# A change to a kernel

A Trainium2 kernel in raw Bass. Each change is traced through the code before it is run; then its result is given, and at the end why.

## The inputs

From the reference program:

~~~python
kernel_name = 'mk_gps_d2_gnn_r64_a6e6fc'
~~~

The reference program's inputs, by name, type and shape:

~~~text
x: float32 [1024, 512]
src: int32 [16384]
dst: int32 [16384]
edge_weight: float32 [16384]
L0_gnn_weight: float32 [512, 512]
L0_mix_ln1_g: float32 [2, 512]
L0_mix_ln1_b: float32 [2, 512]
L0_mix_ln2_g: float32 [2, 512]
L0_mix_ln2_b: float32 [2, 512]
L0_mix_Wq: float32 [2, 512, 512]
L0_mix_bq: float32 [2, 512]
L0_mix_Wk: float32 [2, 512, 512]
L0_mix_bk: float32 [2, 512]
L0_mix_Wv: float32 [2, 512, 512]
L0_mix_bv: float32 [2, 512]
L0_mix_Wo: float32 [2, 512, 512]
L0_mix_bo: float32 [2, 512]
L0_mix_proj: float32 [2, 256, 64]
L0_mix_W1: float32 [2, 512, 2048]
L0_mix_b1: float32 [2, 2048]
L0_mix_W2: float32 [2, 2048, 512]
L0_mix_b2: float32 [2, 512]
L0_ffn_wg: float32 [512, 8]
L0_ffn_bg: float32 [8]
L0_ffn_w1: float32 [8, 512, 1024]
L0_ffn_w3: float32 [8, 512, 1024]
L0_ffn_w2: float32 [8, 1024, 512]
L1_gnn_fc_w: float32 [512, 512]
L1_gnn_fc_b: float32 [512]
L1_gnn_w1_1: float32 [512, 512]
L1_gnn_w2_1: float32 [512, 512]
L1_gnn_b_1: float32 [512]
L1_gnn_w1_2: float32 [512, 512]
L1_gnn_w2_2: float32 [512, 512]
L1_gnn_b_2: float32 [512]
L1_mix_W_v: float32 [512, 512]
L1_mix_W_theta: float32 [512, 512]
L1_ffn_Wa: float32 [3, 160, 160]
L1_ffn_ba: float32 [3, 160]
L1_ffn_Ws: float32 [3, 160, 160]
L1_ffn_bs: float32 [3, 160]
~~~

## The kernel

This version passes the check below. Parts that the changes do not touch are left out, as marked.

~~~python
from contextlib import ExitStack
import math
import numpy as np
import concourse.bass as bass
from concourse import mybir
F32 = mybir.dt.float32
F32R = mybir.dt.float32r
I32 = mybir.dt.int32
U32 = mybir.dt.uint32
ALU = mybir.AluOpType
ACT = mybir.ActivationFunctionType
AX_X = mybir.AxisListType.X
P = 128
N = 1024
D = 512
NT = N // P
NK = D // P
HALF = 512
NE = 16384
# ... lines 20 to 26 stand in the diff
MLP = 4
EXPERTS, EF = 8, 1024
FB = EF // D
VISITS = 15
CHUNKS = 23
PAIRS = 8
RING = 4
DEPTH = 2
# ... lines 35 to 54 left out
    order = []
# ... lines 56 to 62 left out
BLOCK_AT = {key: b for b, key in enumerate(STREAM)}
ON_DVE = [b < 3 or b % 3 == 0 for b in range(len(STREAM))]
LO_COUNT = [sum(1 for c in range(b + 1) if ON_DVE[c] == ON_DVE[b]) for b in range(len(STREAM))]
def job_plan():
    stages = [("xn_T", 8, "AD"), ("gnn_w_T", 4, "AD"), ("par_T", 1, "D"), ("hg", 4, "A"), ("y_T0", 8, "AD"), ("hg", 4, "A"),
              ("edge_T", 1, "D"), ("proj0", 1, "A")]
    for l in range(DEPTH):
# ... lines 70 to 81 left out
        stages += [(f"wo{l}", 3, "D"), (f"o_T{l}", 4, "AD"), (f"wo{l}", 3, "D"), (f"y2_T{l}", 4, "AD"), (f"wo{l}", 2, "D"),
                   (f"up{l}.0", 2, "A"), (f"y2_T{l}", 4, "AD"), (f"up{l}.0", 6, "A"), (f"down{l}.0", 8, "D")]
        for fb in range(1, MLP):
            stages.append((f"up{l}.{fb}", 8, "A"))
            if fb + 1 < MLP or l + 1 == DEPTH:
                stages.append((f"down{l}.{fb}", 8, "D"))
# ... lines 88 to 119 left out
    for name, count, engines in stages:
# ... lines 121 to 128 left out
JOB, JOB_AT, WHO, ACTS, DONES = job_plan()
# ... lines 130 to 134 left out
def gps_network(nc, a, out):
# ... lines 136 to 142 left out
    table_w = nc.dram_tensor("table_w", (TABLE + P, 1), F32, kind="Internal").ap()
    table_c = nc.dram_tensor("table_c", (TABLE + P, 1), F32, kind="Internal").ap()
    slots_x = nc.dram_tensor("slots_x", (CHUNKS * P, D), F32, kind="Internal").ap()
    slots_y = nc.dram_tensor("slots_y", (CHUNKS * P, D), F32, kind="Internal").ap()
# ... lines 147 to 155 left out
        for fb in range(MLP):
# ... lines 157 to 175 left out
        for fb in range(MLP):
# ... lines 177 to 188 left out
    raw_no, split_no, split_count = {}, {}, 0
    for i, b in enumerate(blocks):
        raw_no[b.name] = i
# ... lines 192 to 194 left out
    with ExitStack() as ctx:
# ... lines 196 to 211 left out
        op_a = place("op_a", [P, 2, 4096], F32R, at_a)
# ... lines 213 to 223 left out
        G = place("G", [P, NT, D], F32, at_g)
# ... lines 225 to 230 left out
        zero = place("zero", [P, 2048], F32, at_v)
# ... lines 232 to 246 left out
        order = place("order", [P, P], F32, at_o)
# ... lines 248 to 254 left out
        colv = place("colv", [P, DEPTH, 40])
# ... lines 256 to 289 left out
        over = place("over", [P, EXPERTS, EXPERTS], F32, at_v + 2752)
# ... lines 291 to 333 left out
        job_act = sem("job_act")
        job_done = sem("job_done")
        raw_full = [sem("raw_full0"), sem("raw_full1")]
        squared = sem("squared")
# ... lines 338 to 357 left out
        trash_zeroed = sem("trash_zeroed")
        key_stored = sem("key_stored")
        edge_loaded = sem("edge_loaded")
        zeroed = sem("zeroed")
# ... lines 362 to 373 left out
        slots_zeroed = sem("slots_zeroed")
# ... lines 375 to 396 left out
        ROWS = ["bv0", "bo0", "b20", "bv1", "bo1", "b21", "fc_b", "b_1", "b_2"]
# ... lines 398 to 402 left out
        row_at = {name: i for i, name in enumerate(ROWS)}
# ... lines 404 to 407 left out
        def raw_wait(eng, name):
            r = raw_no[name]
            eng.wait_ge(raw_full[r % 2], 16 * (r // 2 + 1))
        @block.sync
        def _(sp):
            for t in range(NT):
                sp.dma_start(X[:, t, :], x_in[t * P:(t + 1) * P, :]).then_inc(x_loaded, 16)
            def free_raw(r):
                b = blocks[r - 2]
                if b.kind in ("slot", "operand"):
                    sp.wait_ge(lo_done, split_no[b.name] + 1)
                elif b.kind in ("transpose", "counted"):
                    sp.wait_ge(job_full, b.last_job + 1 if b.kind == "transpose" else JOB["deg"] + 1)
                elif b.kind == "added":
                    sp.wait_ge(raw_added, 1 + int(b.name[1]))
            def load(r):
                b = blocks[r]
                if b.kind == "counted":
                    if b.name in ("deg2", "deg3"):
                        sp.wait_ge(deg_read, int(b.name[3]) - 1)
                    else:
                        free_raw(r)
                elif r >= 2 and blocks[r - 2].name in ("deg2", "deg3"):
                    sp.wait_ge(job_full, JOB["deg"] + 1)
                elif r >= 2:
                    free_raw(r)
                if b.name == "hg0":
                    sp.wait_ge(hg_stored, 16 * NT)
                if b.name == "adj0":
                    for s in added:
                        sp.wait_ge(s, 16 * EC)
                n = b.source.shape[1]
# ... lines 440 to 446 stand in the diff
                if b >= 2:
                    sp.wait_ge(edge_row_free, b - 1)
                at = slice(b * EB * P, (b + 1) * EB * P)
                sp.dma_start(key_row[:, b % 2, :, :].rearrange("p c j -> p (c j)"), key_dram[at].partition_broadcast(P))\
                    .then_inc(edge_row[b % 2], 16)
                sp.dma_start(w_row[:, b % 2, :, :].rearrange("p c j -> p (c j)"), a["edge_weight"][at].partition_broadcast(P))\
                    .then_inc(edge_row[b % 2], 16)
            first_l1 = raw_no["deg0"]
            store_at = raw_no["gnn_w"] + 3
            for r in range(first_l1):
                load(r)
                if r == store_at:
                    for t in range(NT):
                        sp.wait_ge(job_act, ACTS[JOB_AT["hg", t]])
                        sp.dma_start(hg_dram[t * P:(t + 1) * P, :], hg[:, t, :]).then_inc(hg_stored, 16)
                    for b in range(EARLY_BATCHES):
# ... lines 463 to 470 stand in the diff
                n, at = visit_tiles(v), visit_chunk(v) * P
                sp.dma_start(x_slot[:, v % 2, 0:n, :], slots_x[at:at + n * P, :].rearrange("(t p) d -> p t d", p=P))\
                    .then_inc(x_slot_loaded[v % 2], 16)
            sp.wait_ge(experts_ready, 1)
            for name in ("adj2", "adj3"):
                sp.wait_ge(lo_done, split_no[name] + 1)
            expert = {}
            for b, (v, which, fb) in enumerate(STREAM):
                if v not in expert:
                    c = visit_column(v)
                    expert[v] = sp.value_load(expert_of[0:1, c:c + 1], min_val=0, max_val=EXPERTS - 1)
                if b == RING:
                    sp.wait_ge(scattered_x, 16 * 2 * NT)
# ... lines 484 to 492 left out
                if b >= RING:
                    lo_wait(sp, b - RING)
                sp.dma_start(ring_raw[b % RING].rearrange("p (k n) -> p k n", k=NK), src).then_inc(block_loaded[b % RING], 16)
            for b in range(len(STREAM) - RING, len(STREAM)):
                lo_wait(sp, b)
            for r in range(first_l1, len(blocks)):
                load(r)
            sp.wait_ge(out_ready, 1)
            for t in range(NT):
                sp.dma_start(out[t * P:(t + 1) * P, :], X[:, t, :]).then_inc(out_stored, 16)
            sp.wait_ge(out_stored, 16 * NT)
        @block.tensor
        def _(pe):
            def bank(n):
                return PS[:, n % BANKS, :]
            def open_job(n):
                if n >= BANKS and "D" in WHO[n - BANKS]:
                    pe.wait_ge(job_done, DONES[n - BANKS])
                elif n >= BANKS:
                    pe.wait_ge(job_act, ACTS[n - BANKS])
            def evacuated(stage, count):
                n = JOB_AT[stage, count - 1]
                if "D" in WHO[n]:
                    pe.wait_ge(job_done, DONES[n])
                else:
                    pe.wait_ge(job_act, ACTS[n])
# ... lines 519 to 524 left out
            def feature_job(n, act, s, m, c):
                open_job(n)
                for k in range(NK):
                    w = slice(k * D + m * P, k * D + m * P + P)
                    t = slice(k * N + c * HALF, k * N + c * HALF + HALF)
# ... lines 530 to 541 left out
            def table_job(n, act, s, half):
                open_job(n)
                for r in range(NT):
                    w = slice(r * 256 + half * P, r * 256 + half * P + P)
                    x = slice(r * D, (r + 1) * D)
# ... lines 547 to 553 left out
            def weight_transpose(stage, name):
                raw_wait(pe, name)
                rb = raw_no[name] % 2
# ... lines 557 to 562 left out
            def half_transposes(stage, src, c):
                for j in range(NK):
                    transpose_job(JOB_AT[stage, 4 * c + j], src, c, j)
# ... lines 566 to 577 left out
            for t in range(4):
                token_job(JOB["hg"] + t, op_a, slot_of["gnn_w"] % SLOTS, t)
            all_transposes("y_T0", G, ln_ready, 3)
            for t in range(4, NT):
                token_job(JOB_AT["hg", t], op_a, slot_of["gnn_w"] % SLOTS, t)
# ... lines 583 to 596 left out
            for l in range(DEPTH):
                for i, (x, w) in enumerate((("q", "wq"), ("k", "wk"))):
                    w_wait(f"{w}{l}")
                    for j in range(8):
                        if i == 0 and l and j == 2:
                            pe.wait_ge(ln_ready, 4 + 4 * l)
                            half_transposes(f"y_T{l}", G, 1)
                        if i == 0 and j % 4 == 0:
# ... lines 605 to 613 stand in the diff
                                           head_sel[:, :], start=True, stop=True)
                    mm.then_inc(job_full, 1)
                w_wait(f"wv{l}")
                for t in range(NT):
                    token_job(JOB[f"v{l}"] + t, op_b, slot_of[f"wv{l}"] % SLOTS, t)
# ... lines 619 to 677 left out
                w_wait(f"wo{l}")
# ... lines 679 to 690 left out
                for fb in range(MLP):
                    w_wait(f"up{l}.{fb}")
# ... lines 693 to 701 left out
                    w_wait(f"down{l}.{fb}")
                    for t in range(NT):
                        if t % 4 == 0:
                            pe.wait_ge(hidden, 8 * (MLP * l + fb) + 4 + t)
# ... lines 706 to 861 left out
            for g in range(2):
# ... lines 863 to 873 left out
                for t in range(NT):
# ... lines 875 to 877 left out
                    token_mms(n, op_a, slot_of[f"gw2.{g}"] % SLOTS, t, False, True).then_inc(job_full, 1)
# ... lines 879 to 935 left out
        def _(act):
            def bank(n):
                return PS[:, n % BANKS, :]
            def ask_row(name, after_job):
                if after_job is not None:
                    act.wait_ge(job_done, DONES[after_job])
                act.dma_start(rowv[:, row_at[name] % 3, :], row_src[name].partition_broadcast(P)).then_inc(row_loaded[row_at[name] % 3], 16)
            def split_hi(name):
                s = slot_of[name]
                if s >= SLOTS:
                    act.wait_ge(job_full, slot_last_job[slot_order[s - SLOTS]] + 1)
                if name == "wk0":
                    act.wait_ge(hg_stored, 16 * NT)
                if name.startswith("gw"):
                    act.wait_ge(scaled, 2 * int(name[4]) + int(name[2]))
                raw_wait(act, name)
                act.activation(W[:, s % SLOTS, 0, :], raw[:, raw_no[name] % 2, :], ACT.Copy).then_inc(hi_done, 1)
# ... lines 953 to 958 left out
            def hi_half(stage, op, c, gb=None, own=False):
                for j in range(NK):
                    n = JOB_AT[stage, 4 * c + j]
                    act.wait_ge(job_full, n + 1)
                    dst = op[:, 0, j * N + c * HALF:j * N + (c + 1) * HALF]
                    if gb is None:
                        act.activation(dst, bank(n), ACT.Copy).then_inc(job_act, 1)
                        continue
                    if own and j % 2:
                        if c:
                            act.wait_ge(job_done, DONES[JOB_AT[stage, j]])
                        act.activation(tmp[:, j, :], bank(n), ACT.Identity, scale=gb[0][:, j:j + 1], bias=gb[1][:, j:j + 1])
                    act.activation(dst, bank(n), ACT.Identity, scale=gb[0][:, j:j + 1], bias=gb[1][:, j:j + 1]).then_inc(job_act, 1)
# ... lines 972 to 974 left out
            def hi_slot(stage, name):
# ... lines 976 to 978 left out
                for k in range(NK):
                    n = JOB[stage] + k
                    act.wait_ge(job_full, n + 1)
                    act.activation(W[:, s % SLOTS, 0, k * D:(k + 1) * D], bank(n), ACT.Copy).then_inc(job_act, 1)
# ... lines 983 to 991 left out
            hi_transposed("xn_T", op_a)
            hi_slot("gnn_w_T", "gnn_w")
            for i in range(3):
                ask_row(ROWS[i], None)
            for c in range(2):
                ln_sqrt(3 + c, c)
            def hg_out(first):
                for t in range(first, first + 4):
                    n = JOB_AT["hg", t]
                    act.wait_ge(job_full, n + 1)
                    act.activation(hg[:, t, :], bank(n), ACT.Copy).then_inc(job_act, 1)
            def projection_out(l):
# ... lines 1004 to 1006 left out
                act.activation(proj[DH:P, 1, :], bank(n)[DH:P, 0:NBF], ACT.Copy, scale=NORMALIZER).then_inc(job_act, 1)
            ln_gb = lambda l, first: (colv[:, l, first:first + 4], colv[:, l, first + 4:first + 8])
# ... lines 1009 to 1011 left out
            split_hi("wq0")
            hg_out(4)
            projection_out(0)
            split_hi("wk0")
            for l in range(DEPTH):
                for i, (x, dst) in enumerate((("q", q_T), ("k", k_T))):
                    for j in range(8):
                        n = JOB_AT[f"{x}{l}", j]
                        m, c = j % 4, j // 4
                        if i == 0 and l and j == 2:
                            hi_half(f"y_T{l}", op_b, 1, ln_gb(l, 0), True)
                        act.wait_ge(job_full, n + 1)
                        act.activation(dst[:, m, c * HALF:(c + 1) * HALF], bank(n), ACT.Identity,
# ... lines 1025 to 1037 stand in the diff
                for hp in range(HEADS // 2):
                    s = f"{l}.{hp}"
                    for t in range(NT):
                        n = JOB["kd" + s] + t
                        act.wait_ge(job_full, n + 1)
                        act.activation(kd[:, :, t, :], bank(n).rearrange("p (h m) -> p h m", h=2), ACT.Copy).then_inc(job_act, 1)
# ... lines 1044 to 1050 left out
                    for h in range(2):
                        act.activation(kd[:, h, :, :], kd[:, h, :, :], ACT.Exp, bias=nkmax[:, h:h + 1]).then_inc(kexp_done, 1)
# ... lines 1053 to 1056 left out
                    act.activation(csum[:, :, :].rearrange("p h d -> p (h d)"), bank(n)[:, 0:2 * VW], ACT.Copy).then_inc(job_act, 1)
                for c in range(2):
                    hi_half(f"o_T{l}", op_a, c)
                split_hi(f"down{l}.0")
# ... lines 1061 to 1063 left out
                for fb in range(MLP):
                    for j in range(8):
                        n = JOB_AT[f"up{l}.{fb}", j]
                        m = fb * 4 + j % 4
# ... lines 1068 to 1074 stand in the diff
                        split_hi(f"down{l}.{fb + 1}")
                if l + 1 < DEPTH:
                    split_hi(f"wq{l + 1}")
                    projection_out(l + 1)
                    for i in range(3):
                        ask_row(ROWS[3 * (l + 1) + i], JOB_AT[f"down{l}.1", 7])
                    ln_sqrt(7 + 4 * l, 0)
                    hi_half(f"y_T{l + 1}", op_b, 0, ln_gb(l + 1, 0), True)
                    ln_sqrt(8 + 4 * l, 1)
            LN1 = 4 * DEPTH + 3
            for h in range(2):
                act.wait_ge(job_full, JOB_AT["up1.3", 7] + 1)
                raw_wait(act, f"hg{h}")
                act.activation(op_b[:, 0, h * BLK:(h + 1) * BLK], raw[:, raw_no[f"hg{h}"] % 2, :], ACT.Copy).then_inc(hi_done, 1)
            for q in range(4):
                split_hi(f"adj{q}")
            for i in range(3):
                ask_row(ROWS[6 + i], JOB_AT["down1.1", 7])
            ln_sqrt(LN1, 0)
            hi_half("xt_T", op_a, 0)
            ln_sqrt(LN1 + 1, 1)
            hi_half("xt_T", op_a, 1)
# ... lines 1097 to 1108 left out
            def block_to_hi(b):
# ... lines 1110 to 1115 left out
                else:
                    act.wait_ge(job_full, JOB_AT["gnn", 7] + 1)
                act.wait_ge(block_loaded[b % RING], 16 * (b // RING + 1))
                act.activation(ring_w[b % RING][:, 0, :], ring_raw[b % RING], ACT.Copy).then_inc(block_hi, 1)
            def x_hi(v):
                for i in range(visit_tiles(v)):
                    n = JOB[f"xT{v}"] + i
                    act.wait_ge(job_full, n + 1)
                    act.activation(x_op[:, v % 2, i, 0, :], bank(n), ACT.Copy).then_inc(job_act, 1)
            def gelu_half(v, fb):
                for i in range(visit_tiles(v)):
                    n = JOB[f"g{fb}.{v}"] + i
                    act.wait_ge(job_full, n + 1)
                    act.activation(h_tok[:, v % 2, i, fb * D:(fb + 1) * D], bank(n), ACT.Gelu).then_inc(job_act, 1)
                block_to_hi(BLOCK_AT[v, "w1", fb] + RING)
            def h_hi(v):
                for i in range(visit_tiles(v)):
                    for j in range(FB):
                        n = JOB[f"hT{v}"] + FB * i + j
                        act.wait_ge(job_full, n + 1)
                        act.activation(h_op[:, i, 0, j * D:(j + 1) * D], bank(n), ACT.Copy).then_inc(job_act, 1)
            def y_out(v):
# ... lines 1138 to 1141 left out
                for i in range(k):
                    n = JOB[f"down_e{v}"] + i
                    act.wait_ge(job_full, n + 1)
                    act.activation(y_slot[:, v % 2, i, :], bank(n), ACT.Copy).then_inc(job_act, 1)
                block_to_hi(BLOCK_AT[v, "w2", 1] + RING)
                act.wait_ge(job_act, ACTS[JOB[f"down_e{v}"] + k - 1])
# ... lines 1148 to 1173 left out
            for t in range(NT):
                n = JOB["xwv"] + t
                act.wait_ge(job_full, n + 1)
                act.activation(xwv[:, t, :], bank(n), ACT.Copy).then_inc(job_act, 1)
            hi_slot("wth_T", "l1_wth")
            for t in range(NT):
                n = JOB["theta"] + t
                act.wait_ge(job_full, n + 1)
                act.activation(theta[:, t, :], bank(n), ACT.Copy).then_inc(job_act, 1)
# ... lines 1183 to 1185 left out
            act.activation(mean_row[:, :], bank(n), ACT.Copy, scale=1.0 / N).then_inc(job_act, 1)
# ... lines 1187 to 1192 left out
            act.activation(w0_T[:, :], bank(n)[0:12, 0:3 * P], ACT.Copy).then_inc(job_act, 1)
            for i, (at, cols) in enumerate(((0, 4 * P), (4 * P, 3 * P + 12))):
                n = JOB["w1_T"] + i
                act.wait_ge(job_full, n + 1)
                act.activation(w1_T[:, 0, at:at + cols], bank(n)[:, 0:cols], ACT.Copy).then_inc(job_act, 1)
# ... lines 1198 to 1211 left out
            def relu(stage, i, layer):
                for m in range(3):
                    n = JOB[f"{stage}{i}"] + m
                    act.wait_ge(job_full, n + 1)
                    act.activation(h_full[:, layer, i % 2, m, :], bank(n), ACT.Relu, bias=b_hid[:, layer, m:m + 1]).then_inc(job_act, 1)
# ... lines 1217 to 1222 left out
        def _(dve):
            def bank(n):
                return PS[:, n % BANKS, :]
            count = [0]
            def link(ins, loop=0):
                count[0] += 1
                ins.then_inc(dchain, 1)
                dve.wait_ge(dchain, count[0] + loop)
# ... lines 1231 to 1255 left out
            def lo_half(stage, op, c, gb=None, own=False):
                for j in range(NK):
                    n = JOB_AT[stage, 4 * c + j]
                    at = slice(j * N + c * HALF, j * N + (c + 1) * HALF)
                    dve.wait_ge(job_act, ACTS[n])
# ... lines 1261 to 1269 left out
            def lo_slot(stage, name):
                s = slot_of[name] % SLOTS
                for k in range(NK):
                    n = JOB[stage] + k
                    at = slice(k * D, (k + 1) * D)
                    dve.wait_ge(job_act, ACTS[n])
# ... lines 1276 to 1278 left out
            def edge_batch(b):
                dve.wait_ge(edge_row[b % 2], 32 * (b // 2 + 1))
                for q in range(EB):
                    mine = keycols[:, 0, b * EB + q:b * EB + q + 1]
                    dve.scalar_tensor_tensor(out=picked[:, 0, q, :], in0=key_row[:, b % 2, q, :], scalar=mine, in1=w_row[:, b % 2, q, :],
                                             op0=ALU.is_equal, op1=ALU.mult)
                    ins = dve.scalar_tensor_tensor(out=picked[:, 1, q, :], in0=key_row[:, b % 2, q, :], scalar=mine, in1=order[:, :],
                                                   op0=ALU.is_equal, op1=ALU.mult)
                ins.then_inc(edge_row_free, 1)
                dve.wait_ge(edge_row_free, b + 1)
                link(dve.tensor_reduce(edge_add[:, :, b * EB:(b + 1) * EB], picked[:, :, :, :], AX_X, ALU.add))
                if b % (EG // EB) < EG // EB - 1:
                    return
                cs = slice((b + 1) * EB - EG, (b + 1) * EB)
                link(dve.tensor_scalar(batch[:, 0, :], edge_add[:, 1, cs], 2.0 * P, None, ALU.is_lt))
                for i in range(2):
                    ins = dve.scalar_tensor_tensor(out=batch[:, 1 + i, :], in0=keycols[:, i, cs], scalar=trash[:, :],
                                                   in1=batch[:, 0, :], op0=ALU.subtract, op1=ALU.mult)
                link(ins)
                for i in range(2):
                    ins = dve.tensor_scalar(edge_ix[:, i, cs], batch[:, 1 + i, :], trash[:, :], None, ALU.add)
                ins.then_inc(edge_ready, 1)
# ... lines 1301 to 1304 left out
            lo_transposed("xn_T", op_a)
# ... lines 1306 to 1308 left out
            dve.tensor_copy(colv[:, :, :].rearrange("p l c -> p (l c)"), bank(n)[:, 0:2 * 40]).then_inc(job_done, 1)
# ... lines 1310 to 1315 left out
            for i in range(2):
                ins = dve.scalar_tensor_tensor(out=edge_f[:, 2 + i, :], in0=edge_f[:, 1 - i, :], scalar=float(N),
# ... lines 1318 to 1320 left out
            ln_gb = lambda l, first: (colv[:, l, first:first + 4], colv[:, l, first + 4:first + 8])
            for c in range(2):
                lo_half("y_T0", op_b, c, ln_gb(0, 0))
            for l in range(DEPTH):
# ... lines 1325 to 1329 left out
                for i, (x, src) in enumerate((("q", q_T), ("k", k_T))):
                    for j in range(8):
                        n = JOB_AT[f"{x}{l}", j]
                        at = src[:, j % 4, (j // 4) * HALF:(j // 4 + 1) * HALF]
                        dve.wait_ge(job_act, ACTS[n])
# ... lines 1335 to 1342 stand in the diff
                link(ins)
                row_wait(f"bv{l}")
                if l == 0:
                    dve.wait_ge(key_stored, 16)
                for t in range(NT):
                    n = JOB[f"v{l}"] + t
                    dve.wait_ge(job_full, n + 1)
                    if t == 0:
                        dve.wait_ge(job_act, ACTS[JOB[f"dk{l}"]])
                    link(dve.tensor_tensor(G[:, t, :], bank(n), rowv[:, row_at[f"bv{l}"] % 3, :], ALU.add))
                    dve.tensor_tensor(V[:, t, :, 0:DH], G[:, t, :].rearrange("p (h d) -> p h d", h=HEADS),
                                      dexp[:, 1, t, :].unsqueeze(2).to_broadcast([P, HEADS, DH]), ALU.mult)
                    dve.tensor_copy(V[:, t, :, DH], dexp[:, 1, t, :]).then_inc(job_done, 1)
                for hp in range(HEADS // 2):
                    s = f"{l}.{hp}"
                    for t in range(NT):
                        n = JOB["kd" + s] + t
                        dve.wait_ge(job_act, ACTS[n])
# ... lines 1361 to 1364 left out
                    for t in range(NT):
# ... lines 1366 to 1371 left out
                        dve.tensor_tensor(G[:, t, :].rearrange("p (h m) -> p h m", h=2), bank(n).rearrange("p (h m) -> p h m", h=2),
                                          nqmax[:, t, :].unsqueeze(2).to_broadcast([P, 2, NBF]), ALU.add).then_inc(job_done, 1)
# ... lines 1374 to 1380 left out
                    def normalise(t):
# ... lines 1382 to 1389 left out
                        dve.tensor_tensor(o_tok[:, t, hp * P:(hp + 1) * P].rearrange("p (h d) -> p h d", h=2), num[:, t % 2, :, 0:DH],
                                          rden[:, t % 2, :].unsqueeze(2).to_broadcast([P, 2, DH]), ALU.mult).then_inc(job_done, 1)
# ... lines 1392 to 1395 left out
                    for h in range(2):
                        ins = dve.tensor_tensor(ctx_sb[:, 2 * h:2 * h + 2, :], bank(n)[:, 2 * h * VW:2 * (h + 1) * VW].rearrange("p (m d) -> p m d", m=2),
                                                vsum[:, 2 * hp + h, :].unsqueeze(1).to_broadcast([P, 2, VW]), ALU.add)
                    ins.then_inc(job_done, 1)
                    dve.wait_ge(job_act, ACTS[JOB["csum" + s]])
# ... lines 1401 to 1404 left out
                    if hp == HEADS // 2 - 1:
                        lo_half(f"o_T{l}", op_a, 0)
                    for t in range(4, NT):
                        normalise(t)
                for t in range(NT):
                    if t == 3:
                        lo_half(f"o_T{l}", op_a, 1)
# ... lines 1412 to 1415 left out
                    n = JOB_AT[f"wo{l}", t]
# ... lines 1417 to 1421 left out
                lo_half(f"y2_T{l}", op_b, 1, ln_gb(l, 16), True)
                for fb in range(MLP):
                    for j in range(8):
                        n = JOB_AT[f"up{l}.{fb}", j]
# ... lines 1426 to 1435 stand in the diff
                            dve.tensor_tensor(X[:, 4 * h:4 * h + 4, :].rearrange("p t n -> p (t n)"),
# ... lines 1437 to 1443 stand in the diff
                        link(ins)
                    last = fb + 1 == MLP and l + 1 < DEPTH
                    for t in range(NT):
                        if last and t == 4:
                            half_norm(7 + 4 * l, 0, G)
                        elif last and t == 6:
                            lo_half(f"y_T{l + 1}", op_b, 0, ln_gb(l + 1, 0), True)
                        n = JOB_AT[f"down{l}.{fb}", t]
                        dve.wait_ge(job_full, n + 1)
                        dve.tensor_tensor(X[:, t, :], X[:, t, :], bank(n), ALU.add).then_inc(job_done, 1)
# ... lines 1454 to 1461 stand in the diff
            LN1 = 4 * DEPTH + 3
            dve.wait_ge(gate_loaded, 32)
            link(dve.tensor_copy(wg[:, 0, :, :], wg_raw[:, :, :]))
            dve.tensor_tensor(wg[:, 1, :, :], wg_raw[:, :, :], wg[:, 0, :, :].bitcast(F32), ALU.subtract).then_inc(wg_ready, 1)
            for t in range(NT):
                if t == 4:
                    half_norm(LN1, 0, G)
                elif t == 6:
                    lo_half("xt_T", op_a, 0)
                n = JOB_AT["gnn", t]
# ... lines 1472 to 1476 left out
            lo_half("xt_T", op_a, 1)
            n = JOB["gate"]
            bc = lambda ap: ap.unsqueeze(2).to_broadcast([P, NT, EXPERTS])
            be = lambda ap: ap.unsqueeze(1).to_broadcast([P, NT, EXPERTS])
            sc, ex1, ex2, oh1, oh2, wk = (g8[:, i, :, :] for i in (0, 2, 3, 4, 5, 1))
# ... lines 1482 to 1487 left out
            dve.tensor_tensor(wk, sc, bc(m1), ALU.subtract).then_inc(copied, 1)
            dve.wait_ge(achain, 1)
            link(dve.tensor_reduce(s1, wk, AX_X, ALU.add))
            link(dve.reciprocal(r, s1))
            link(dve.tensor_tensor(sc, wk, bc(r), ALU.mult))
# ... lines 1493 to 1499 left out
            link(dve.scalar_tensor_tensor(out=wk, in0=oh1, scalar=-4.0, in1=sc, op0=ALU.mult, op1=ALU.add))
            link(dve.tensor_reduce(m2, wk, AX_X, ALU.max))
            first_of(oh2, wk, m2)
# ... lines 1503 to 1508 left out
            row8 = lambda ap: ap.unsqueeze(1).to_broadcast([P, NT, EXPERTS])
# ... lines 1510 to 1512 left out
            link(dve.tensor_tensor(over[:, :, :], ranks[:, NT, :].unsqueeze(2).to_broadcast([P, EXPERTS, EXPERTS]),
# ... lines 1514 to 1517 left out
            link(dve.tensor_tensor(spread[:, :, :, :], halves[:, :, :].unsqueeze(2).to_broadcast([P, 2, EXPERTS + 1, EXPERTS]),
                                   before_e[:, :, :].unsqueeze(1).to_broadcast([P, 2, EXPERTS + 1, EXPERTS]), ALU.mult))
# ... lines 1520 to 1574 left out
            def x_lo(v):
                for i in range(visit_tiles(v)):
                    n = JOB[f"xT{v}"] + i
                    dve.wait_ge(job_act, ACTS[n])
                    dve.tensor_tensor(x_op[:, v % 2, i, 1, :], bank(n), x_op[:, v % 2, i, 0, :].bitcast(F32), ALU.subtract)\
                       .then_inc(job_done, 1)
            def h_lo(v):
                for i in range(visit_tiles(v)):
                    for j in range(FB):
                        n = JOB[f"hT{v}"] + FB * i + j
                        at = slice(j * D, (j + 1) * D)
                        dve.wait_ge(job_act, ACTS[n])
                        dve.tensor_tensor(h_op[:, i, 1, at], bank(n), h_op[:, i, 0, at].bitcast(F32), ALU.subtract).then_inc(job_done, 1)
            def gated(v, fb):
                for i in range(visit_tiles(v)):
                    n = JOB[f"u{fb}.{v}"] + i
                    at = slice(fb * D, (fb + 1) * D)
                    dve.wait_ge(job_act, ACTS[JOB[f"g{fb}.{v}"] + i])
# ... lines 1593 to 1629 left out
            for t in range(NT):
                n = JOB["xkv"] + t
                dve.wait_ge(job_full, n + 1)
                if t == 0:
                    dve.wait_ge(job_act, ACTS[JOB["mean"]])
# ... lines 1635 to 1657 left out
            for i, (at, cols) in enumerate(((0, 4 * P), (4 * P, 3 * P + 12))):
                n = JOB["w1_T"] + i
                dve.wait_ge(job_act, ACTS[n])
# ... lines 1661 to 1710 left out
            for j in range(4):
                n = JOB["u_T"] + j
                dve.wait_ge(job_full, n + 1)
                dve.tensor_copy(u_T[:, j // 2, (j % 2) * HALF:(j % 2 + 1) * HALF], bank(n)[0:12, :]).then_inc(job_done, 1)
            def alu_split(layer, i):
                n = JOB[f"alu_mid{i}" if layer else f"alu_in{i}"]
                for s in range(2):
                    dve.wait_ge(job_act, ACTS[n + s])
# ... lines 1719 to 1722 left out
            for i in range(STEPS + 2):
# ... lines 1724 to 1727 left out
                if i > 1:
# ... lines 1729 to 1731 left out
                    dve.tensor_copy(y_T[GE_LO * pos:GE_LO * pos + 4, c * HALF:(c + 1) * HALF], bank(n)[0:4, :]).then_inc(job_done, 1)
# ... lines 1733 to 1757 left out
            for pos in range(2):
                ins = dve.tensor_tensor(onehot[:, pos, :, :], onehot[:, pos, :, :],
                                        masks[:, 5, :].unsqueeze(2).to_broadcast([P, NT, 16]), ALU.mult)
            link(ins)
            link(dve.tensor_scalar(masks[:, 0, :], yo[:, 0, 1, :, 1], 0.5, None, ALU.is_gt))
            for pos in range(2):
                at = slice(OUT_LO + 16 * pos, OUT_LO + 16 * pos + 16)
# ... lines 1765 to 1770 left out
        def _(pool):
            count = [0]
            def link(ins):
                count[0] += 1
                ins.then_inc(pchain, 1)
                pool.wait_ge(pchain, count[0])
            def lo(name):
                r = raw_no[name]
# ... lines 1779 to 1792 left out
            pool.memset(vsum[:, :, DH:VW], KERNEL_EPS * N)
# ... lines 1794 to 1808 left out
            link(pool.memset(zero[:, :], 0.0))
# ... lines 1810 to 1812 left out
            for i, name in enumerate(("src", "dst")):
# ... lines 1814 to 1817 left out
                    pool.dma_start(proj_nat[:, i, h, :], a["L0_mix_proj"][0][i * P:(i + 1) * P, :]).then_inc(proj_loaded, 16)
            pool.wait_ge(raw_full[0], 16)
            pool.wait_ge(raw_full[1], 16)
            for tb in (table_w, table_c):
# ... lines 1822 to 1827 stand in the diff
            pool.dma_start(key_dram.rearrange("(c p) -> c p", p=P), edge_f[:, 2, :]).then_inc(key_stored, 16)
            pool.dma_start(wg_raw[:, :, :], a["L0_ffn_wg"].rearrange("(k p) e -> p k e", p=P)).then_inc(gate_loaded, 16)
            def projection(l):
                if l:
# ... lines 1832 to 1835 left out
            scattered = [0]
            def scatter(n):
                for _ in range(n):
                    c = scattered[0]
# ... lines 1840 to 1846 stand in the diff
                        if c:
                            pool.wait_ge(added[i], 16 * c)
                        pool.indirect_dma_start(out=tb, out_offset=bass.IndirectOffsetOnAxis(ap=edge_ix[:, i, c:c + 1].bitcast(U32), axis=0),
                                                in_=edge_add[:, i, c:c + 1], in_offset=None, compute_op=ALU.add).then_inc(added[i], 16)
                    scattered[0] += 1
# ... lines 1852 to 1884 stand in the diff
                    pool.indirect_dma_start(out=slots_x, out_offset=bass.IndirectOffsetOnAxis(ap=slot_ix[:, c, t:t + 1].bitcast(U32), axis=0),
                                            in_=G[:, t, :], in_offset=None).then_inc(scattered_x, 16)
            for b in range(len(STREAM)):
                if not ON_DVE[b]:
# ... lines 1889 to 1893 left out
            for t in range(NT):
                for c in range(2):
                    pool.indirect_dma_start(out=y_got[:, 2 * t + c, :], out_offset=None, in_=slots_y,
                                            in_offset=bass.IndirectOffsetOnAxis(ap=slot_ix[:, c, t:t + 1].bitcast(U32), axis=0))\
                        .then_inc(gathered[t], 16)
            def gcn_scale(g, which):
# ... lines 1900 to 1902 left out
                r = raw_no[name]
# ... lines 1904 to 1907 left out
                for k in range(NK):
                    at = slice(k * D + k * P, k * D + (k + 1) * P)
# ... lines 1910 to 1913 left out
            for tile in (w1_a, w1_r, w2_n):
                ins = pool.memset(tile[(slice(None),) * len(tile.shape)], 0.0)
            link(ins)
            for p, (w, b) in enumerate((("L1_ffn_Wa", "L1_ffn_ba"), ("L1_ffn_Ws", "L1_ffn_bs"))):
                at = p * GE_LO
                with nc.allow_non_contiguous_dma(reason="a few hundred numbers"):
                    for i, col in enumerate((0, 35)):
# ... lines 1921 to 1926 left out
                    for twice in (0, 2 * GE_LO):
                        rest = slice(twice + at, twice + at + GE_LO)
# ... lines 1929 to 1949 left out
            def rest_split(layer, i):
# ... lines 1951 to 1953 left out
                pool.wait_ge(job_act, ACTS[n])
# ... lines 1955 to 1977 left out
~~~

## The check

Each version is built for the chip and then run in the instruction-level simulator with its race detector on. The run must end, and the outputs must be finite and agree with the reference within bounds. A version can fail by a data race, a semaphore race, a deadlock, NaN or inf, wrong values, a read of memory that it has not written, or a refusal by the build. The simulator fills memory that was never written with NaN and refuses most reads of bytes that still belong to an earlier tile.

## Change 1, to the kernel above

~~~diff
--- before.py
+++ after.py
@@ -20,7 +20,9 @@
 EC = NE // P
 EB = 4
 EG = 16
-EARLY_BATCHES = 8
+EARLY_BATCHES = 4
+MLP_BATCHES = 6
+LATE_BATCH = 25
 TABLE = N * N
 HEADS, DH, NBF = 8, 64, 256
 VW = DH + 1
@@ -440,7 +442,7 @@
                 sp.dma_start(raw[:, r % 2, :].rearrange("p (k n) -> p k n", k=n), b.source).then_inc(raw_full[r % 2], 16)
             def edge_rows(b):
                 if b == 0:
-                    sp.wait_ge(zeroed, 128)
+                    sp.wait_ge(zeroed, 144)
                     sp.wait_ge(key_stored, 16)
                 if b == EARLY_BATCHES:
                     sp.wait_ge(job_full, JOB_AT["o_b0.3", 0])
@@ -463,8 +465,11 @@
                         edge_rows(b)
                 for fb in range(MLP):
                     if r == raw_no[f"down0.{fb}"] + 2:
-                        for b in range(EARLY_BATCHES + 7 * fb, min(EARLY_BATCHES + 7 * fb + 7, EC // EB)):
+                        for b in range(EARLY_BATCHES + MLP_BATCHES * fb, min(EARLY_BATCHES + MLP_BATCHES * (fb + 1), LATE_BATCH)):
                             edge_rows(b)
+                if r == raw_no["wv1"]:
+                    for b in range(LATE_BATCH, EC // EB):
+                        edge_rows(b)
             def load_x_slots(v):
                 if v >= 2:
                     sp.wait_ge(job_full, JOB[f"xT{v - 2}"] + visit_tiles(v - 2))
@@ -605,9 +610,10 @@
                             evacuated(f"y_T{l}", 4 if j == 0 else 8)
                         feature_job(JOB_AT[f"{x}{l}", j], op_b, slot_of[f"{w}{l}"] % SLOTS, j % 4, j // 4)
                     n = JOB[f"d{x}{l}"]
-                    pe.wait_ge(squared, 16 * l + 8 * i + 8)
                     open_job(n)
                     for t in range(NT):
+                        if t % 4 == 0:
+                            pe.wait_ge(squared, 16 * l + 8 * i + 4 + t)
                         for m in range(NK):
                             at = slice((t % 4) * P, (t % 4 + 1) * P)
                             mm = pe.matmul(bank(n)[:, t * HEADS + 2 * m:t * HEADS + 2 * m + 2], G[:, 4 * (t // 4) + m, at],
@@ -1025,13 +1031,19 @@
                                        bias=colv[:, l, 8 + 4 * i + m:9 + 4 * i + m]).then_inc(job_act, 1)
                         if i == 0 and l and j == 2:
                             split_hi(f"wk{l}")
-                        if j == 3:
-                            split_hi(f"wv{l}" if i == 0 else f"wo{l}")
+                        if i == 0 and j == 3:
+                            split_hi(f"wv{l}")
                     n = JOB[f"d{x}{l}"]
                     act.wait_ge(job_full, n + 1)
                     act.activation(dexp[:, i, :, :].rearrange("p t h -> p (t h)"), bank(n)[:, 0:NT * HEADS], ACT.Exp,
                                    scale=-1.0).then_inc(job_act, 1)
+                split_hi(f"wo{l}")
                 split_hi(f"up{l}.0")
+                if l == 0:
+                    act.wait_ge(zeroed, 144)
+                    act.dma_start(slots_x.rearrange("(c a p) d -> c a (p d)", c=CHUNKS, a=16),
+                                  slots_y[0:P, :].rearrange("(a p) d -> a (p d)", a=16).unsqueeze(0).to_broadcast([CHUNKS, 16, P // 16 * D]))\
+                        .then_inc(slots_zeroed, 16)
                 n = JOB[f"vsum{l}"]
                 act.wait_ge(job_full, n + 1)
                 act.activation(vsum[:, :, 0:DH], bank(n).rearrange("p (h d) -> p h d", h=HEADS), ACT.Copy).then_inc(job_act, 1)
@@ -1068,7 +1080,9 @@
                         if fb == 0 and j == 2:
                             hi_half(f"y2_T{l}", op_b, 1, ln_gb(l, 16), True)
                         act.wait_ge(job_full, n + 1)
-                        act.activation(G[:, j, :], bank(n), ACT.Gelu, bias=colv[:, l, 24 + m:25 + m]).then_inc(job_act, 1)
+                        at = slice(j % 4 * N + j // 4 * HALF, j % 4 * N + (j // 4 + 1) * HALF)
+                        act.activation(G[:, j, :], bank(n), ACT.Gelu, bias=colv[:, l, 24 + m:25 + m])
+                        act.activation(op_a[:, 0, at], bank(n), ACT.Gelu, bias=colv[:, l, 24 + m:25 + m]).then_inc(job_act, 1)
                         if j == 3 and fb + 1 < MLP:
                             split_hi(f"up{l}.{fb + 1}")
                     if fb + 1 < MLP:
@@ -1335,8 +1349,10 @@
                         if i == 1 and j == 0:
                             dve.wait_ge(job_full, JOB[f"dq{l}"] + 1)
                         dve.tensor_tensor(G[:, j, :], at, at, ALU.mult).then_inc(squared, 1)
-                        if l == 0 and j % 2:
-                            edge_batch(4 * i + j // 2)
+                        if l == 0 and i == 1 and j % 2:
+                            edge_batch(j // 2)
+                        if l == 1 and j % 2 and 8 * i + j > 1:
+                            edge_batch(LATE_BATCH - 1 + 4 * i + j // 2)
                 row_wait(f"bo{l}")
                 for t in range(NT):
                     ins = dve.tensor_tensor(X[:, t, :], X[:, t, :], rowv[:, row_at[f"bo{l}"] % 3, :], ALU.add)
@@ -1426,10 +1442,9 @@
                         m, c = j % 4, j // 4
                         at = slice(m * N + c * HALF, m * N + (c + 1) * HALF)
                         dve.wait_ge(job_act, ACTS[n])
-                        link(dve.tensor_copy(op_a[:, 0, at], G[:, j, :]))
                         dve.tensor_tensor(op_a[:, 1, at], G[:, j, :], op_a[:, 0, at].bitcast(F32), ALU.subtract).then_inc(hidden, 1)
                         if l == 0 and j % 2 and j < 7:
-                            edge_batch(EARLY_BATCHES + 7 * fb + j // 2)
+                            edge_batch(EARLY_BATCHES + MLP_BATCHES * fb + j // 2)
                         if l + 1 == DEPTH and fb == 0 and j % 4 == 3:
                             h = j // 4
                             raw_wait(dve, f"x{h}")
@@ -1437,7 +1452,7 @@
                                               X[:, 4 * h:4 * h + 4, :].rearrange("p t n -> p (t n)"),
                                               raw[:, raw_no[f"x{h}"] % 2, :], ALU.add).then_inc(raw_added, 1)
                             dve.wait_ge(raw_added, h + 1)
-                    if fb == 1:
+                    if fb == (MLP - 1 if l == 0 else 1):
                         row_wait(f"b2{l}")
                         for t in range(NT):
                             ins = dve.tensor_tensor(X[:, t, :], X[:, t, :], rowv[:, row_at[f"b2{l}"] % 3, :], ALU.add)
@@ -1454,8 +1469,8 @@
                         if last:
                             dve.wait_ge(job_done, DONES[n])
                             row_stats(t)
-                        if l == 0 and t % 2 and not last:
-                            edge_batch(EARLY_BATCHES + 7 * fb + 3 + t // 2)
+                        if l == 0 and t % 2 and t < 7 and not last:
+                            edge_batch(EARLY_BATCHES + MLP_BATCHES * fb + 3 + t // 2)
                     if last:
                         half_norm(8 + 4 * l, 1, G)
                         lo_half(f"y_T{l + 1}", op_b, 1, ln_gb(l + 1, 0), True)
@@ -1822,6 +1837,7 @@
                 for h in range(4):
                     pool.dma_start(tb[h * (TABLE // 4):(h + 1) * (TABLE // 4), :].rearrange("(p n) o -> p (n o)", p=P), zero[:, :])\
                         .then_inc(zeroed, 16)
+            pool.dma_start(slots_y[0:P, :], zero[:, 0:D]).then_inc(zeroed, 16)
             for tb in (table_w, table_c):
                 pool.dma_start(tb[TABLE:TABLE + P, :], zero[:, 0:1]).then_inc(trash_zeroed, 16)
             pool.wait_ge(keys_ready, 1)
@@ -1840,7 +1856,8 @@
                     if c == EC:
                         return
                     if c == 0:
-                        pool.wait_ge(slots_zeroed, 32)
+                        pool.wait_ge(zeroed, 144)
+                        pool.wait_ge(trash_zeroed, 32)
                     if c % EG == 0:
                         pool.wait_ge(edge_ready, c // EG + 1)
                     for i, tb in enumerate((table_w, table_c)):
@@ -1852,33 +1869,27 @@
             for l in range(DEPTH):
                 for name in ("wq", "wk", "wv", "wo"):
                     lo(f"{name}{l}")
-                    if name == "wk" and l == 0:
-                        pool.wait_ge(zeroed, 128)
-                        pool.wait_ge(trash_zeroed, 32)
-                        for i, tb in enumerate((table_w, table_c)):
-                            n = CHUNKS * P // 2
-                            pool.dma_start(slots_x[i * n:(i + 1) * n, :].rearrange("(a b) d -> a (b d)", a=P // 2),
-                                           tb[0:n * D, :].rearrange("(a b) o -> a (b o)", a=P // 2)).then_inc(slots_zeroed, 16)
                     if l and name != "wq":
-                        scatter(5)
+                        scatter(6)
                 lo(f"up{l}.0")
                 for hp in range(HEADS // 2):
                     pool.wait_ge(kmax_ready, 4 * l + hp + 1)
                     pool.partition_all_reduce(kmaxp[:, 1, :], kmaxp[:, 0, :], P, bass.bass_isa.ReduceOp.max).then_inc(kmax_all, 1)
-                    scatter(7)
+                    scatter(8 if l else 4)
                 lo(f"down{l}.0")
                 if l + 1 < DEPTH:
                     projection(l + 1)
                 for fb in range(MLP):
-                    for name in ("up", "down"):
+                    for i, name in enumerate(("up", "down")):
                         if fb + 1 < MLP:
                             lo(f"{name}{l}.{fb + 1}")
-                        scatter(4)
+                        scatter(3 if l else (0, 4, 6, 6, 6, 6, 6, 6)[2 * fb + i])
             scatter(EC)
             for h in range(2):
                 lo(f"hg{h}")
             for q in range(4):
                 lo(f"adj{q}")
+            pool.wait_ge(slots_zeroed, 16)
             pool.wait_ge(slots_ready, 1)
             for t in range(NT):
                 for c in range(2):
~~~

### Trace

1. Hunks in order.
   - Constants: EARLY_BATCHES 4, MLP_BATCHES 6, LATE_BATCH 25.
   - `zeroed` is waited for at 144.
   - SP edge row loads are redistributed, with a late group after `wv1`.
   - PE waits on `squared` in two halves.
   - ACT: `split_hi(wo)` moves after the k jobs, and a new ACT DMA fills `slots_x` from `slots_y`.
   - ACT writes GELU twice, to `G` and to `op_a[:,0]`. DVE loses its copy.
   - DVE edge batches are renumbered. The `b20` row add moves from fb 1 to fb 3.
   - Pool: new `slots_y` zero DMA. The block that waited for `zeroed`/`trash_zeroed` and filled `slots_x` goes. `trash_zeroed` moves into `scatter`, scatter counts change, and `slots_zeroed` is waited for at 16.

2. Batch numbering. EC is 128, so there are 32 batches.
   - Layer 0, i=1, j=1,3,5,7 gives 0..3.
   - MLP: fb 0 gives 4,5,6 in up and 7,8,9 in down at t=1,3,5. fb 1 gives 10..15 and fb 2 gives 16..21. fb 3 gives 22,23,24 only, since `last` is true.
   - Layer 1: q at j=3,5,7 gives 25,26,27, and k gives 28..31.
   - SP loads 0..3, 4..9, 10..15, 16..21, 22..24, 25..31. The sets agree.

3. Can SP block a weight that the batches need? Before `wo1`, `edge_rows(31)` waits for `edge_row_free` 30, that is batch 29 at k1 j=3. That needs `wq1` and `wk1`, loaded before `wv1`. ACT asks for `wo1` only after all the k jobs. In layer 0, `edge_rows(3)` waits for batch 1 at k0 j=3, the same point at which the old batch 5 stood. There is no cycle in the printed lines.

4. Scatter counts. Four of 4 give 16, the tuple sums to 40, giving 56, three of 6 give 74, four of 8 give 106, and eight of 3 reach the cap of 128.
   - c=16 needs batch 7 (down0.0 t=1), after `lo(down0.1)`.
   - c=32 needs batch 11 (up0.1 j=3).
   - c=48 needs batch 15.
   - c=64 needs batch 19 (down0.2 t=1), and Pool is then past layer 0.
   - c=96 needs batch 27 and falls in the layer 1 head-pair loop.
   - c=112 needs batch 31, also before it.
   No deadlock.

5. PE squares. At t=0 the wait is 16l+8i+4, and matmuls t 0..3 read `G[:, 0..3]`, the first four products. At t=4 it is +8 for G 4..7. The k products start after `dq` is full. This closes.

6. Double GELU. Could ACT overwrite `op_a[:,0]` while PE still reads it for the previous down? ACT first waits for `job_full` of up fb+1, which PE issues after down fb, and matmuls complete in order. DVE's read of the old hi half precedes `hidden`, which that down waited for. The increment is on the second activation, and the Trainium skill (TensorE page) calls ScalarE's queue strict FIFO, so `G` is written too. This closes. Both outputs take the same input and bias, so the lo half stays correct.

7. Zero fills. Eight table quarters plus `slots_y` make nine DMAs, 144. The `slots_y` source is 128 by 512. For `slots_x`, each of 23 chunks has 16 rows of 8*512 elements, and the source broadcasts 16 rows of 4096, so the shapes agree. ACT waits for 144 before reading. Pool waits for `slots_zeroed` 16 before its indirect writes. This closes.

8. The removed Pool block carried `pool.wait_ge(trash_zeroed, 32)` before `lo("wv0")`. Does anything need it? `zero` lies at `at_v`, and the trash DMAs read `zero[:, 0:1]`. The old chain was trash wait, `lo(wv0)`, PE v0, DVE write of `V`. Now the wait is in `scatter`, after the first `kmax_ready`. DVE waits for `key_stored`, a different DMA, and the skill's DMA page says completion on one queue is not ordered. If `V` lies at `at_v`, that write is unordered with the trash reads. V's placement is left out, so this is a strong suspicion only. The `zeroed` reads are covered: batch 0 follows `edge_row`, issued after SP waited for 144.

9. The moved row add. `b20` is ROWS index 2, slot 2 of `rowv`; `b21` is index 5, slot 5 % 3 = 2. The overwriting load is `ask_row(ROWS[3 * (l + 1) + i], JOB_AT[f"down{l}.1", 7])`, which waits only for `job_done` of down0.1 tile 7. With the add at fb 1, DVE had read `b20` before that increment. Now the add runs under `fb == (MLP - 1 if l == 0 else 1)`, at fb 3, after up0.3's lo halves and before down0.3's evacuation. The `job_done` value is met two rounds earlier.

10. Does another wait on ACT order it? ACT reaches `ask_row` after all the up0.3 activations, `split_hi("wq1")` and `projection_out(1)`. The up0.3 activations do not depend on the add. `split_hi` waits for a PE job on an earlier slot and for a raw load. `projection_out(1)` presumably waits for the proj1 job. PE starts down0.3 on `hidden`, which DVE raises before the add, so the first full down jobs prove nothing about it. Only proj1 reusing the bank of a down0.3 tile would help. Its stage line is left out, but ACT drains proj1 before the first half of `y_T1`, which DVE needs at t=6. With eight banks, the reused bank would be an up0.3 one, released by ACT. No printed line orders the `b21` DMA after DVE's eight reads of `b20`.

11. Weighing. The `rowv` slot 2 overwrite is a write against reads with only a stale `job_done` wait between them, and it is the firmer fault. The trash read of `zero` against `V` is earlier in the run but depends on an unseen placement. Both are unordered accesses. If data did land early, values would be wrong too, but the race detector should report first. The forecast is a data race.

Verdict before the run: it fails with a data race (chance of passing: 15 in 100).

### Result

The version failed with a data race.

~~~text
RaceCondition: Single-core race (core 0)
WRITE(rowv_86) without proper synchronization with prior op WRITE(rowv_86) that updates row_loaded2 to 16, but this WRITE only waited on row_loaded2 >= 0. Both are SDMA packets (numbered per (queue, engine) ring, over the whole run, in the order their producers registered them): prior is packets on HWDGE queue of Activation (qActDynamicHW) engines 0,1,2,3,4,5,6,7,8,9,10,11,12,13,14,15 (#16 on engine 0); current is packets on HWDGE queue of Activation (qActDynamicHW) engines 0,1,2,3,4,5,6,7,8,9,10,11,12,13,14,15 (#20 on engine 0): same ring (engine 0), but no packet from #16 up to (not includin [cut]
Prior Instruction I-9895 : ACT DMACopy out=[dt.float32@rowv_86_set+1024:[[1536, 128], [1, 512]]] in=[dt.float32@in_L0_mix_b2_dram_set:[[0, 128], [1, 512]]] queue=qActDynamicHW mode=Copy oob_is_err=True cce_op=AluOpType.bypass single_packet=False ant_dge_precooked=True  update:S[row_loaded2]+=16
Current Instruction I-10310 : ACT DMACopy wait:S[job_done]>=202 out=[dt.float32@rowv_86_set+1024:[[1536, 128], [1, 512]]] in=[dt.float32@in_L0_mix_b2_dram_set+512:[[0, 128], [1, 512]]] queue=qActDynamicHW mode=Copy oob_is_err=True cce_op=AluOpType.bypass single_packet=False ant_dge_precooked=True  update:S[row_loaded2]+=16
~~~

## Trying a fix

Steps 9 and 10 found it: `I-10310` loads `b21` into slot 2 of `rowv`, filled with `b20` by `I-9895`, after only `job_done` 202, tile 7 of down0.1. The wait must name a tile that DVE evacuates after the moved add; the message is cut.

~~~diff
--- before.py
+++ after.py
@@ -1092,5 +1092,5 @@
                     projection_out(l + 1)
                     for i in range(3):
-                        ask_row(ROWS[3 * (l + 1) + i], JOB_AT[f"down{l}.1", 7])
+                        ask_row(ROWS[3 * (l + 1) + i], JOB_AT[f"down{l}.{MLP - 1}", 0])
                     ln_sqrt(7 + 4 * l, 0)
                     hi_half(f"y_T{l + 1}", op_b, 0, ln_gb(l + 1, 0), True)
~~~

DVE waits for `b20`, adds, links the last add, and only then evacuates tile 0 of down0.3, so its `job_done` orders both the reads and the earlier load. ACT needs nothing from itself there: DVE first wants `ln_sqrt(7)` after tile 3, so no cycle appears. Layer 1 keeps its add at fb 1. Left-out placements used by the late edge batches could still hide another race. Chance of passing: 82 in 100.

The patched version passed the check.

The pass confirms the moved wait: tile 0 of down0.3 follows DVE's `row_wait` and adds. It cures the fault and keeps the add at fb 3; the patched version was not run on a chip. `bv1` and `bo1` now wait there too, though only `b21` needs it. That DVE needs `ln_sqrt(7)` only after tile 3 rests partly on the left-out `half_norm`. The body of `row_wait` is left out too; that it waits for the full count of the row's load is inferred from its name and from the pass.

## Why change 1 failed

Two DMAs that write the same bytes are not ordered by sharing a queue: the Trainium skill (DMA page) says so, and asks for a wait on the first one's full completion count. The message applies that rule to two writes, so the missing link is `row_wait`, and not only the reads that step 9 follows.

Before the change `row_wait` and the adds stood at fb 1, ahead of the down0.1 evacuations, so the awaited `job_done` implied that `b20` had landed and been read.

A chip can be harmed: by the code nothing stops `b21` from replacing `b20` before DVE reads it, although the early `b20` load itself has likely landed (not run).

The trace in hindsight. The forecast of a data race was right, and steps 9 and 10 decided it. Step 11 names "a write against reads"; that hazard is real, but the checker named the two DMA writes, because the same move took `row_wait` out of the chain. Step 10 rests on left-out lines: the proj1 stage, and the bank count in `BANKS`.

Step 8's doubt did not come true: the failing run got past layer 0's writes to `V` without a report there, and the patched version passed with the same `trash_zeroed` placement. The likely protection is `key_stored`. Pool issues that DMA after the trash DMAs, and within one ring a later packet's write comes after an earlier packet's read; DVE waits for it before writing `V`. This covers the trash reads on each engine that carries packets of both DMAs. The step's remark on completion order is true but does not cover that case, and step 11's "Both are unordered accesses" goes too far for the trash reads. The batch and scatter counts recount correctly.

To carry over. When a consumer and its load wait move to a later loop round, find every reload of that buffer slot and check that the job its guard awaits still comes after the moved wait and reads, or that another wait orders the reload after both.
